# A change to a kernel

A Trainium2 kernel in raw Bass. Each change is traced through the code before it is run; then its result is given, and at the end why.

## The inputs

From the reference program:

~~~python
kernel_name = 'mk_seq_postln_d1_jaxref_r4_a786d5'
_drawn_inputs = setup_inputs
def setup_inputs(seed: int=0):
    np.random.seed(seed)
    _w = jnp.asarray
    def _L0_attn_setup():
        import jax, jax.numpy as jnp
        import numpy as np
        B, N, E, H = (2, 512, 256, 16)
        D = E // H
        LN_EPS = 1e-05
        key = jax.random.key(seed)
        k1, k2 = jax.random.split(key)
        x = jax.random.normal(k1, (B, N, E), dtype=jnp.float32)
        gamma = jnp.ones((E,), dtype=jnp.float32)
        beta = jnp.zeros((E,), dtype=jnp.float32)
        w_qkv = jax.random.normal(k2, (3 * E, E), dtype=jnp.float32) * E ** (-0.5)
        return {'x': x, 'gamma': gamma, 'beta': beta, 'w_qkv': w_qkv}
    _L0_attn_in = _L0_attn_setup()
    def _L0_ffn_setup():
        import jax, jax.numpy as jnp
        import numpy as np
        D_IN, D_HID = (256, 1024)
        def _ternary(key, shape):
            return jax.random.randint(key, shape, -1, 2).astype(jnp.float32)
        def _tlin(x, w, s):
            return jnp.einsum('bsi,oi->bso', x, w) * s
        key = jax.random.key(seed)
        ks = jax.random.split(key, 12)
        inv = lambda fan: 1.0 / np.sqrt(fan).astype(np.float32)
        return {'x': jax.random.normal(ks[0], (4, 512, D_IN), dtype=jnp.float32), 'w1_w': _ternary(ks[1], (D_HID, D_IN)), 'w1_s': jax.random.uniform(ks[2], (D_HID,), dtype=jnp.float32) * inv(D_IN), 'w2_w': _ternary(ks[3], (D_HID, D_IN)), 'w2_s': jax.random.uniform(ks[4], (D_HID,), dtype=jnp.float32) * inv(D_IN), 'h1_w': _ternary(ks[5], (D_HID, D_HID)), 'h1_s': jax.random.uniform(ks[6], (D_HID,), dtype=jnp.float32) * inv(D_HID), 'h2_w': _ternary(ks[7], (D_HID, D_HID)), 'h2_s': jax.random.uniform(ks[8], (D_HID,), dtype=jnp.float32) * inv(D_HID), 'w3_w': _ternary(ks[9], (D_IN, D_HID)), 'w3_s': jax.random.uniform(ks[10], (D_IN,), dtype=jnp.float32) * inv(D_HID)}
    _L0_ffn_in = _L0_ffn_setup()
    _d = {'L0_attn_x': _L0_attn_in['x'], 'L0_attn_gamma': _L0_attn_in['gamma'], 'L0_attn_beta': _L0_attn_in['beta'], 'L0_attn_w_qkv': _L0_attn_in['w_qkv'], 'L0_ffn_w1_w': _L0_ffn_in['w1_w'], 'L0_ffn_w1_s': _L0_ffn_in['w1_s'], 'L0_ffn_w2_w': _L0_ffn_in['w2_w'], 'L0_ffn_w2_s': _L0_ffn_in['w2_s'], 'L0_ffn_h1_w': _L0_ffn_in['h1_w'], 'L0_ffn_h1_s': _L0_ffn_in['h1_s'], 'L0_ffn_h2_w': _L0_ffn_in['h2_w'], 'L0_ffn_h2_s': _L0_ffn_in['h2_s'], 'L0_ffn_w3_w': _L0_ffn_in['w3_w'], 'L0_ffn_w3_s': _L0_ffn_in['w3_s']}
    _x0 = _d['L0_attn_x']
    _d['L0_attn_x'] = jax.random.normal(jax.random.fold_in(jax.random.key(seed), 1), (1, 4096, 256), dtype=_x0.dtype)
    del _x0
    return _d
def setup_inputs(seed=0):
    import zlib
    import numpy as np
    out = dict(_drawn_inputs(seed))
    spreads = {'L0_attn_gamma': (1.0, 0.2), 'L0_attn_beta': (0.0, 0.1)}
    factors = {'L0_ffn_w1_w': 8.0,
     'L0_ffn_w1_s': 8.0,
     'L0_ffn_w2_w': 8.0,
     'L0_ffn_w2_s': 8.0,
     'L0_ffn_h1_w': 8.0,
     'L0_ffn_h1_s': 8.0,
     'L0_ffn_h2_w': 8.0,
     'L0_ffn_h2_s': 8.0,
     'L0_ffn_w3_w': 8.0,
     'L0_ffn_w3_s': 8.0}
    for name, (base, spread) in spreads.items():
        noise = np.random.default_rng([zlib.crc32(name.encode()), seed]).standard_normal(out[name].shape)
        drawn = base * np.exp(spread * noise) if base else spread * noise
        out[name] = jnp.asarray(drawn.astype(out[name].dtype))
    for name, factor in factors.items():
        out[name] = (out[name] * factor).astype(out[name].dtype)
    return out
~~~

## The kernel

This version passes the check below. Parts that the changes do not touch are left out, as marked.

~~~python
import concourse.bass as bass
from concourse import mybir
from contextlib import ExitStack
fp32 = mybir.dt.float32
fp32r = mybir.dt.float32r
bf16 = mybir.dt.bfloat16
int32 = mybir.dt.int32
ALU = mybir.AluOpType
ACT = mybir.ActivationFunctionType
AX = mybir.AxisListType
S, E, H, FF = 4096, 256, 16, 1024
D = E // H
P = 128
EC, FC = E // P, FF // P
QB = 512
NJ = S // QB
TI = QB // P
G, GH = 4, 4
GE = GH * D
LOW_BITS = 12
WC = 2048
EPS = 1e-5
MASK = -1e30
VW = 32
ROWS = 4 * D
MROW = P - 2
NST, NMX, NPB = 3, 3, 2
AV_AFTER = 3
NQ = 4
def tiles_of(j):
    return TI * (j + 1)
TBASE = [sum(tiles_of(i) for i in range(j)) for j in range(NJ + 1)]
NT = TBASE[NJ]
def max_unit(j, n):
    h, rest = divmod(n, TI * (j + 1))
    i, c = divmod(rest, j + 1)
    return h, i, c, QB if c < j else P * (i + 1)
NEXT = NJ
def units_of(J):
    return GH * TI * (J % NJ + 1)
class Plan:
    def __init__(self, steps, preps, maxima, lead):
        self.steps, self.preps, self.maxima = steps, preps, maxima
        self.prep_at = {at: J for J, at in preps.items() if at}
        self.base = {J: sum(units_of(i) for i in maxima if i < J) for J in maxima}
        ahead = [(J, n) for J in maxima for n in range(units_of(J))]
        self.units, at = {}, 0
        for j in steps:
            T = tiles_of(j)
            goal = min(len(ahead), sum(1 for J, _ in ahead if J <= j + 1) + lead[j])
            first = NEXT_MAX_AT if j == NJ - 1 else 0
            begin, stop = at, T - 2 if T > 4 else T
            for t in range(T):
                upto = begin + (goal - begin) * max(0, min(t + 1, stop) - first) // (stop - first)
                self.units[j, t] = ahead[at:upto]
                at = upto
        self.rest = ahead[at:]
        self.misc = [(kind, J) for J in preps if not preps[J] for kind in ("qk", "v")]
        if not steps:
            self.misc += [("max", J) for J in maxima]
        for j in steps:
            for t in range(tiles_of(j)):
                if t == 0 and j > 0:
                    self.misc.append(("acc", j - 1))
                if (j, t) in self.prep_at:
                    self.misc += [("qk", self.prep_at[j, t]), ("v", self.prep_at[j, t])]
                self.misc += [("max", J) for J, n in self.units[j, t] if n == units_of(J) - 1]
        if steps:
            self.misc.append(("acc", NJ - 1))
    def prep_count(self, J):
        return 1 + list(self.preps).index(J)
    def max_count(self, J):
        return 1 + self.maxima.index(J)
    def stages(self, j, t):
        return self.prep_at.get((j, t)), self.units[j, t]
LEAD = [0, 8, 12, 16, 20, 24, 0, 0]
NEXT_MAX_AT = 14
WITHIN = {J: (J - 2, 1) for J in range(2, NJ)}
START = Plan([], {NEXT: None, NEXT + 1: None}, [NEXT], LEAD)
GROUP = Plan(range(NJ), {**WITHIN, NEXT: (NJ - 1, 6), NEXT + 1: (NJ - 1, 10)}, list(range(1, NEXT + 1)), LEAD)
LAST = Plan(range(NJ), WITHIN, list(range(1, NJ)), LEAD)
def block_kernel(nc, x, gamma, beta, wqkv, w1, s1, w2, s2, h1w, h1s, h2w, h2s, w3, s3, out):
    with ExitStack() as ctx:
        def sb(name, shape, dt=fp32):
            return ctx.enter_context(nc.sbuf_tensor(name, shape, dt))
        xres = sb("xres", [P, S // P, E])
        ident = sb("ident", [P, P])
        eps = sb("eps", [P, 1])
        low_bits = sb("low_bits", [1, 1], int32)
        banks = [ctx.enter_context(nc.psum_tensor(f"bank{i}", [P, 512], fp32)) for i in range(8)]
        with ExitStack() as own:
            def sba(name, shape, dt=fp32):
                return own.enter_context(nc.sbuf_tensor(name, shape, dt))
            xnT = sba("xnT", [P, EC, S])
            KS = sba("KS", [P, GH, S], fp32r)
            QS = sba("QS", [P, NQ, GH, QB], fp32r)
            V = sba("V", [P, S // P, GH, VW])
            qscale = sba("qscale", [P, 1])
            mask = sba("mask", [P, P], bf16)
            ident16 = sba("ident16", [P, P], bf16)
            normalise(nc, x, gamma, beta, xres, ident, eps, xnT, KS, QS, V, qscale, mask, ident16, banks)
            attend(nc, wqkv, xres, ident, xnT, KS, QS, V, qscale, mask, ident16, banks,
                   (w1, w2, h1w, h2w, w3), low_bits)
        inexact = nc.values_load(low_bits[0:1, 0:1], min_val=0, max_val=2 ** LOW_BITS - 1)
# ... lines 105 to 110 left out
def clear(nc, sems):
    for s in sems:
        nc.gpsimd.sem_clear(s)
    nc.all_engine_barrier()
def normalise(nc, x, gamma, beta, xres, ident, eps, xnT, KS, QS, V, qscale, mask, ident16, banks):
    with ExitStack() as ctx:
        def sem(name):
            return ctx.enter_context(nc.semaphore(name))
        def sb(name, shape, dt=fp32):
            return ctx.enter_context(nc.sbuf_tensor(name, shape, dt))
# ... lines 121 to 137 left out
        block = ctx.enter_context(nc.Block())
        @block.sync
        def _(sp):
            sp.dma_start(gb[:, 0, :], gamma).then_inc(const_load, 16)
            sp.dma_start(gb[:, 1, :], beta).then_inc(const_load, 16)
            for c in range(NJ):
                sp.dma_start(xres[:, TI * c:TI * (c + 1), :],
                             x[0, QB * c:QB * (c + 1), :].rearrange("(t p) e -> p t e", p=P)).then_inc(x_load[c], 16)
        @block.gpsimd
        def _(pool):
            pool.memset(ident[:, :], 0.0).then_inc(zeroed, 1)
            pool.memset(mask[:, :], 0.0).then_inc(zeroed, 1)
            pool.memset(eps[:, :], EPS).then_inc(consts, 1)
            pool.memset(qscale[:, :], float(D) ** -0.5).then_inc(zeroed, 1)
            pool.wait_ge(zeroed, 3)
            pool.affine_select(out=ident[:, :], in_=ident[:, :], compare_op=ALU.not_equal, fill=1.0, base=0,
                               pattern=[[-1, P]], channel_multiplier=1).then_inc(consts, 1)
            pool.affine_select(out=mask[:, :], in_=mask[:, :], compare_op=ALU.is_ge, fill=MASK, base=0,
                               pattern=[[-1, P]], channel_multiplier=1).then_inc(consts, 1)
            pool.affine_select(out=qscale[:, :], in_=qscale[:, :], compare_op=ALU.is_gt, fill=1.0, base=GE,
                               pattern=[[0, 1]], channel_multiplier=-1).then_inc(consts, 1)
            pool.memset(V[:, :, :, :], 0.0).then_inc(zeroed, 1)
            pool.wait_ge(zeroed, 4)
            pool.memset(V[:, :, :, D:D + 1], 1.0).then_inc(consts, 1)
            pool.wait_ge(consts, 5)
            pool.memset(KS[ROWS:P, :, :].bitcast(fp32), 0.0).then_inc(zeroed, 1)
            pool.wait_ge(zeroed, 5)
            pool.memset(QS[ROWS:P, :, :, :].bitcast(fp32), 0.0).then_inc(zeroed, 1)
            pool.wait_ge(zeroed, 6)
            low = KS[P - 32:P, :, :]
            pool.affine_select(out=low, in_=low.bitcast(fp32), compare_op=ALU.is_gt, fill=1.0, base=MROW - (P - 32),
                               pattern=[[0, GH], [0, S]], channel_multiplier=-1).then_inc(consts, 1)
        @block.scalar
        def _(act):
            act.wait_ge(const_load, 32)
            def deviation(c):
                act.wait_ge(stat_done, 2 * TI * (c + 1))
                act.activation(std[:, :, :], mv[:, :, 1:2], ACT.Sqrt, bias=eps[:, :]).then_inc(std_done, 1)
            act.wait_ge(consts, 1)
            deviation(0)
            for c in range(NJ):
                if c < NJ - 1:
                    deviation(c + 1)
                for f in range(EC):
                    act.wait_ge(xnt_ready, EC * c + f + 1)
                    act.activation(xnT[:, f, QB * c:QB * (c + 1)], banks[(EC * c + f) % 4][:, :], ACT.Identity,
                                   scale=gb[:, 0, f:f + 1], bias=gb[:, 1, f:f + 1]).then_inc(xnt_done, 1)
        @block.vector
        def _(dve):
            for c in range(NJ):
                base = 2 * TI * c
                dve.wait_ge(x_load[c], 16)
                for i in range(TI):
                    dve.bn_stats(stats[:, i, :], xres[:, TI * c + i, :]).then_inc(stat_done, 1)
                dve.wait_ge(stat_done, base + TI)
                for i in range(TI):
                    dve.bn_aggr(mv[:, i, :], stats[:, i, :]).then_inc(stat_done, 1)
                dve.wait_ge(std_done, c + 1)
                dve.reciprocal(rstd[:, :, :], std[:, :, :]).then_inc(rstd_done, 1)
                dve.wait_ge(rstd_done, c + 1)
                if c >= 2:
                    dve.wait_ge(xnt_ready, EC * (c - 1))
                for i in range(TI):
                    dve.tensor_scalar(xn[:, c % 2, i, :], xres[:, TI * c + i, :], mv[:, i, 0:1], rstd[:, i, :],
                                      ALU.subtract, ALU.mult).then_inc(xn_done, 1)
            dve.wait_ge(consts, 2)
            dve.tensor_copy(ident16[:, :], ident[:, :]).then_inc(cast_done, 1)
        @block.tensor
        def _(pe):
            pe.wait_ge(consts, 2)
            for c in range(NJ):
                pe.wait_ge(xn_done, TI * (c + 1))
                for f in range(EC):
                    n = EC * c + f
                    if n >= 4:
                        pe.wait_ge(xnt_done, n - 3)
                    for i in range(TI):
                        last = pe.transpose(banks[n % 4][:, P * i:P * (i + 1)],
                                            xn[:, c % 2, i, P * f:P * (f + 1)], ident[:, :])
                    last.then_inc(xnt_ready, 1)
def attend(nc, wqkv, xres, ident, xnT, KS, QS, V, qscale, mask, ident16, banks, ff_weights, low_bits):
    with ExitStack() as ctx:
        sems = []
        def sem(name):
            sems.append(ctx.enter_context(nc.semaphore(name)))
            return sems[-1]
        def sb(name, shape, dt=fp32):
            return ctx.enter_context(nc.sbuf_tensor(name, shape, dt))
        PR = sb("PR", [P, NPB, GH, QB])
        wg = sb("wg", [P, EC, 3 * GE])
        qk_hi = sb("qk_hi", [P, QB], fp32r)
        qk_lo = sb("qk_lo", [P, QB], fp32r)
        acc_sb = sb("acc_sb", [P, QB])
        pm = sb("pm", [P, GH * TI, NJ])
        rowmax = sb("rowmax", [P, GH * TI])
        mneg = sb("mneg", [P, 2, GH * TI], fp32r)
        mrow = sb("mrow", [2 * GH * TI, P], fp32r)
        recip = sb("recip", [P, TI, GH, 1])
        attn = sb("attn", [P, TI, GH, D])
        low_row = sb("low_row", [1, P])
        low_part = sb("low_part", [P, 1])
# ... lines 239 to 241 left out
        ST, MX, ACC, MISC = banks[0:NST], banks[NST:NST + NMX], banks[6], banks[7]
# ... lines 243 to 249 left out
        mx_ready = sem("mx_ready")
        mx_done = sem("mx_done")
        rowmax_done = sem("rowmax_done")
        mneg_hi = sem("mneg_hi")
        mneg_done = sem("mneg_done")
        mt_ready = sem("mt_ready")
        mrow_done = sem("mrow_done")
        max_stacked = sem("max_stacked")
        st_ready = sem("st_ready")
        exp_done = sem("exp_done")
        masked = sem("masked")
        av_done = sem("av_done")
        acc_done = sem("acc_done")
        at_ready = sem("at_ready")
        recip_done = sem("recip_done")
        attn_done = sem("attn_done")
        res_done = sem("res_done")
        first_chunk = sem("first_chunk")
        chunk_load = [sem(f"chunk_load{i}") for i in range(2)]
        or_done = sem("or_done")
        row_load = sem("row_load")
        def st_count(j, t, h):
            return GH * (TBASE[j] + t) + h + 1
        def st_bank(j, t, h):
            return ST[(st_count(j, t, h) - 1) % NST]
        def tile_count(j, t):
            return TBASE[j] + t + 1
        def weight_chunks():
            for w in ff_weights:
                r = WC // w.shape[1]
                for at in range(0, w.shape[0], P * r):
                    yield w[at:at + P * r, :].rearrange("(p r) f -> p (r f)", r=r).bitcast(int32)
        n_chunks = len(list(weight_chunks()))
        def program(g, plan):
            block = ctx_g.enter_context(nc.Block())
            @block.sync
            def _(sp):
                def load_weights():
                    if NJ - 1 in plan.preps:
                        sp.wait_ge(v_ready, plan.prep_count(NJ - 1))
                    sp.dma_start(wg[:, :, :], wqkv[bass.ds(g + 1, 1), :, :].rearrange("o p (c f) -> p (o c) f", c=EC))\
                      .then_inc(wg_load, 16)
                def stack(j, part, rows_q, rows_k):
                    for r in rows_q:
                        for h in range(GH):
                            sp.dma_start(QS[r * D:(r + 1) * D, j % NQ, h, :].bitcast(fp32),
                                         part[h * D:(h + 1) * D, :].bitcast(fp32)).then_inc(stacked, 16)
                    for r in rows_k:
                        for h in range(GH):
                            sp.dma_start(KS[r * D:(r + 1) * D, h, QB * j:QB * (j + 1)].bitcast(fp32),
                                         part[GE + h * D:GE + (h + 1) * D, :].bitcast(fp32)).then_inc(stacked, 16)
                def stack_block(J):
                    sp.wait_ge(hi_done, plan.prep_count(J))
                    stack(J % NJ, qk_hi, (0, 2), (0, 1))
                    sp.wait_ge(lo_done, plan.prep_count(J))
                    stack(J % NJ, qk_lo, (1, 3), (2, 3))
                def stack_max(J):
                    j = J % NJ
                    sp.wait_ge(mrow_done, plan.max_count(J))
                    for part in range(2):
                        sp.dma_start(QS[MROW + part:MROW + part + 1, j % NQ, :, :].bitcast(fp32),
                                     mrow[part * GH * TI:(part + 1) * GH * TI, :].bitcast(fp32)).then_inc(max_stacked, 16)
                if not plan.steps:
                    load_weights()
                    for J in plan.preps:
                        stack_block(J)
                    for J in plan.maxima:
                        stack_max(J)
                for j in plan.steps:
                    for t in range(tiles_of(j)):
                        if (j, t) == (NJ - 2, 0) and NEXT in plan.preps:
                            load_weights()
                        prepared, units = plan.stages(j, t)
                        if prepared:
                            stack_block(prepared)
                        for J, n in units:
                            if n == units_of(J) - 1:
                                stack_max(J)
                if plan is LAST:
                    sp.wait_ge(v_ready, plan.prep_count(NJ - 1))
                    for n, chunk in enumerate(weight_chunks()):
                        if n == 0:
                            sp.dma_start(ored, chunk).then_inc(first_chunk, 16)
                            continue
                        if n >= 3:
                            sp.wait_ge(or_done, n - 2)
                        sp.dma_start(chunks[n % 2], chunk).then_inc(chunk_load[n % 2], 16)
                    sp.wait_ge(or_done, n_chunks + 2)
                    sp.dma_start(low_row[:, :], low_part[:, :]).then_inc(row_load, 16)
                if NEXT in plan.preps:
                    sp.wait_ge(wg_load, 16)
                sp.wait_ge(stacked, 16 * 32 * len(plan.preps))
                sp.wait_ge(max_stacked, 32 * len(plan.maxima))
            @block.gpsimd
            def _(pool):
                for j in plan.steps:
                    for i in range(TI):
                        t = TI * j + i
                        pool.wait_ge(exp_done, st_count(j, t, GH - 1))
                        diag = PR[:, t % NPB, :, P * i:P * (i + 1)]
                        pool.affine_select(out=diag, in_=diag, compare_op=ALU.is_ge, fill=0.0, base=0,
                                           pattern=[[0, GH], [1, P]], channel_multiplier=-1).then_inc(masked, 1)
            @block.scalar
            def _(act):
                def prepare(J):
                    j, count = J % NJ, plan.prep_count(J)
                    act.wait_ge(qk_ready, count)
                    if count > 1:
                        act.wait_ge(stacked, 16 * 32 * (count - 1))
                    act.activation(qk_hi[:, :], MISC[:, :], ACT.Copy, scale=qscale[:, :]).then_inc(hi_done, 1)
                    act.wait_ge(v_ready, count)
                    act.activation(V[:, TI * j:TI * (j + 1), :, 0:D],
                                   MISC[:, 0:TI * GE].rearrange("p (i h d) -> p i h d", i=TI, h=GH),
                                   ACT.Copy).then_inc(v_done, 1)
                def copy_max(J):
                    count = plan.max_count(J)
                    act.wait_ge(mt_ready, count)
                    if count > 1:
                        act.wait_ge(max_stacked, 32 * (count - 1))
                    act.activation(mrow[:, :], MISC[0:2 * GH * TI, 0:P], ACT.Copy).then_inc(mrow_done, 1)
                def copy_acc(j):
                    act.wait_ge(av_done, tile_count(j, tiles_of(j) - 1))
                    if j >= 1:
                        act.wait_ge(at_ready, j)
                    act.activation(acc_sb[:, :], ACC[:, :], ACT.Copy).then_inc(acc_done, 1)
                if not plan.steps:
                    for J in plan.preps:
                        prepare(J)
                    for J in plan.maxima:
                        copy_max(J)
                for j in plan.steps:
                    for t in range(tiles_of(j)):
                        prepared, units = plan.stages(j, t)
                        off = max(0, P * (t - TI * j))
                        for h in range(GH):
                            act.wait_ge(st_ready, st_count(j, t, h))
                            if h == 0 and tile_count(j, t) > NPB:
                                act.wait_ge(av_done, tile_count(j, t) - NPB)
                            act.activation(PR[:, t % NPB, h, off:QB], st_bank(j, t, h)[:, off:QB], ACT.Exp)\
                               .then_inc(exp_done, 1)
                        if prepared:
                            prepare(prepared)
                        for J, n in units:
                            if n == units_of(J) - 1:
                                copy_max(J)
                    copy_acc(j)
            @block.vector
            def _(dve):
                def split(J):
                    count = plan.prep_count(J)
                    dve.wait_ge(hi_done, count)
                    if count > 1:
                        dve.wait_ge(stacked, 16 * 32 * (count - 1))
                    dve.scalar_tensor_tensor(out=qk_lo[:, :], in0=MISC[:, :], scalar=qscale[:, :],
                                             in1=qk_hi[:, :].bitcast(fp32), op0=ALU.mult, op1=ALU.subtract)\
                       .then_inc(lo_done, 1)
                def maximum(J, n):
                    h, i, c, width = max_unit(J % NJ, n)
                    v = plan.base[J] + n
                    dve.wait_ge(mx_ready, v + 1)
                    dve.reduce_max(pm[:, h * TI + i, c:c + 1], MX[v % NMX][:, 0:width], AX.X).then_inc(mx_done, 1)
                def row_maximum(J):
                    j, count = J % NJ, plan.max_count(J)
                    dve.wait_ge(mx_done, plan.base[J] + units_of(J))
                    dve.tensor_reduce(rowmax[:, :], pm[:, :, 0:j + 1], axis=AX.X, op=ALU.max).then_inc(rowmax_done, 1)
                    dve.wait_ge(rowmax_done, count)
                    if count > 1:
                        dve.wait_ge(mt_ready, count - 1)
                    dve.tensor_scalar(mneg[:, 0, :], rowmax[:, :], -1.0, None, ALU.mult).then_inc(mneg_hi, 1)
                    dve.wait_ge(mneg_hi, count)
                    dve.scalar_tensor_tensor(out=mneg[:, 1, :], in0=rowmax[:, :], scalar=-1.0,
                                             in1=mneg[:, 0, :].bitcast(fp32), op0=ALU.mult, op1=ALU.subtract)\
                       .then_inc(mneg_done, 1)
                def attention_out(j):
                    dve.wait_ge(at_ready, j + 1)
                    sums = MISC[:, :].rearrange("p (i h w) -> p i h w", i=TI, h=GH)
                    dve.reciprocal(recip[:, :, :, :], sums[:, :, :, D:D + 1]).then_inc(recip_done, 1)
                    dve.wait_ge(recip_done, j + 1)
                    dve.tensor_tensor(attn[:, :, :, :], sums[:, :, :, 0:D],
                                      recip[:, :, :, :].broadcast_to([P, TI, GH, D]), ALU.mult).then_inc(attn_done, 1)
                    dve.wait_ge(attn_done, j + 1)
                    own = xres[:, TI * j:TI * (j + 1), bass.ds(g * GE, GE)]
                    dve.tensor_tensor(own, own, attn[:, :, :, :].rearrange("p i h d -> p i (h d)"), ALU.add)\
                       .then_inc(res_done, 1)
                def test_weights():
# ... lines 435 to 440 left out
                    dve.wait_ge(or_done, n_chunks - 1)
                    dve.tensor_scalar(ored, ored, 2 ** LOW_BITS - 1, None, ALU.bitwise_and).then_inc(or_done, 1)
                    dve.wait_ge(or_done, n_chunks)
                    dve.tensor_reduce(low_max[:, :], ored, axis=AX.X, op=ALU.max).then_inc(or_done, 1)
                    dve.wait_ge(or_done, n_chunks + 1)
                    dve.tensor_copy(low_part[:, :], low_max[:, :]).then_inc(or_done, 1)
                    dve.wait_ge(row_load, 16)
                    dve.tensor_reduce(low_bits[:, :], low_row[:, :], axis=AX.X, op=ALU.max).then_inc(or_done, 1)
                    dve.wait_ge(or_done, n_chunks + 3)
                if not plan.steps:
                    for J in plan.preps:
                        split(J)
                    for J, n in plan.rest:
                        maximum(J, n)
                    for J in plan.maxima:
                        row_maximum(J)
                for j in plan.steps:
                    for t in range(tiles_of(j)):
                        prepared, units = plan.stages(j, t)
                        for J, n in units:
                            maximum(J, n)
                            if n == units_of(J) - 1:
                                row_maximum(J)
                        if t == 0 and j > 0:
                            attention_out(j - 1)
                        if prepared:
                            split(prepared)
                if plan is LAST:
                    test_weights()
                if plan.steps:
                    attention_out(NJ - 1)
            @block.tensor
            def _(pe):
                def misc_free(kind, j):
                    at = plan.misc.index((kind, j))
                    if at == 0:
                        return
                    kind, j = plan.misc[at - 1]
                    if kind == "qk":
                        pe.wait_ge(lo_done, plan.prep_count(j))
# ... lines 481 to 486 left out
                def project(J):
                    j = J % NJ
                    if J == NEXT:
                        pe.wait_ge(wg_load, 16)
                    misc_free("qk", J)
                    for c in range(EC):
                        last = pe.matmul(MISC[:, :], wg[:, c, 0:2 * GE], xnT[:, c, QB * j:QB * (j + 1)],
                                         start=(c == 0), stop=(c == EC - 1))
                    last.then_inc(qk_ready, 1)
                    misc_free("v", J)
                    for i in range(TI):
                        at = QB * j + P * i
                        for c in range(EC):
                            last = pe.matmul(MISC[:, GE * i:GE * (i + 1)], xnT[:, c, at:at + P],
                                             wg[:, c, 2 * GE:3 * GE], start=(c == 0), stop=(c == EC - 1))
                    last.then_inc(v_ready, 1)
                def maximum(J, n):
                    j = J % NJ
                    h, i, c, width = max_unit(j, n)
                    v = plan.base[J] + n
                    if n == 0 and J in plan.preps:
                        pe.wait_ge(stacked, 16 * 32 * plan.prep_count(J))
                    if v >= NMX:
                        pe.wait_ge(mx_done, v - NMX + 1)
                    diagonal = c == j
                    last = pe.matmul(MX[v % NMX][:, 0:width], QS[0:MROW, j % NQ, h, P * i:P * (i + 1)],
                                     KS[0:MROW, h, QB * c:QB * c + width], start=True, stop=not diagonal)
                    if diagonal:
                        last = pe.matmul(MX[v % NMX][:, width - P:width], ident16[:, :], mask[:, :],
                                         start=False, stop=True)
                    last.then_inc(mx_ready, 1)
                def transpose_max(J):
                    misc_free("max", J)
                    pe.wait_ge(mneg_done, plan.max_count(J))
                    pe.transpose(MISC[0:2 * GH * TI, 0:P], mneg[:, :, :].rearrange("p a n -> p (a n)").bitcast(fp32),
                                 ident[:, :]).then_inc(mt_ready, 1)
                def score(j, t, h):
                    off = max(0, P * (t - TI * j))
                    if t == 0 and h == 0 and j in plan.maxima:
                        pe.wait_ge(max_stacked, 32 * plan.max_count(j))
                    if st_count(j, t, h) > NST:
                        pe.wait_ge(exp_done, st_count(j, t, h) - NST)
                    pe.matmul(st_bank(j, t, h)[:, off:QB], KS[:, h, P * t:P * (t + 1)], QS[:, j % NQ, h, off:QB],
                              start=True, stop=True).then_inc(st_ready, 1)
                def product(j, t):
                    off = max(0, P * (t - TI * j))
                    if t == 0:
                        if j >= 1:
                            pe.wait_ge(acc_done, j)
                        if j in plan.preps:
                            pe.wait_ge(v_done, plan.prep_count(j))
                    if t >= TI * j:
                        pe.wait_ge(masked, t + 1)
                    pe.wait_ge(exp_done, st_count(j, t, GH - 1))
                    for h in range(GH):
                        last = pe.matmul(ACC[VW * h:VW * (h + 1), off:QB], V[:, t, h, :], PR[:, t % NPB, h, off:QB],
                                         start=(t == 0), stop=(t == tiles_of(j) - 1))
                    last.then_inc(av_done, 1)
                def transpose_acc(j):
                    misc_free("acc", j)
                    pe.wait_ge(acc_done, j + 1)
                    for i in range(TI):
                        last = pe.transpose(MISC[:, P * i:P * (i + 1)], acc_sb[:, P * i:P * (i + 1)], ident[:, :])
                    last.then_inc(at_ready, 1)
                if not plan.steps:
                    for J in plan.preps:
                        project(J)
                    for J, n in plan.rest:
                        maximum(J, n)
                    for J in plan.maxima:
                        transpose_max(J)
                for j in plan.steps:
                    for t in range(tiles_of(j)):
                        prepared, units = plan.stages(j, t)
                        for h in range(GH):
                            score(j, t, h)
                            for J, n in units[len(units) * h // GH:len(units) * (h + 1) // GH]:
                                maximum(J, n)
                            if h == AV_AFTER and t > 0:
                                product(j, t - 1)
                        if t == 0 and j > 0:
                            transpose_acc(j - 1)
                        if prepared:
                            project(prepared)
                        for J, n in units:
                            if n == units_of(J) - 1:
                                transpose_max(J)
                    product(j, tiles_of(j) - 1)
                if plan.steps:
                    transpose_acc(NJ - 1)
        with ExitStack() as ctx_g:
            program(-1, START)
        clear(nc, sems)
        with nc.Fori(0, G - 1) as g:
            with ExitStack() as ctx_g:
                program(g, GROUP)
            clear(nc, sems)
        with ExitStack() as ctx_g:
            program(G - 1, LAST)
def feed_forward_exact(nc, w1, s1, w2, s2, h1w, h1s, h2w, h2s, w3, s3, out, xres, ident, eps, banks):
    with ExitStack() as ctx:
        sems = []
        def sem(name, kept=False):
            s = ctx.enter_context(nc.semaphore("e_" + name))
            if not kept:
                sems.append(s)
            return s
        def sb(name, shape, dt=fp32):
            return ctx.enter_context(nc.sbuf_tensor("e_" + name, shape, dt))
        NB = 4
        NR, NTMP = 6, 4
        RING, TB = banks[0:NR], banks[6:8]
        UNITS = 3 * FC
        NS = 2 * TI
        NY = 3 * TI
# ... lines 602 to 607 left out
        s3_sb = sb("s3_sb", [P, E])
        x1T = sb("x1T", [P, 2, EC, QB], fp32r)
        hid = sb("hid", [P, 2, 2, FC, QB], fp32r)
        tmp = sb("tmp", [P, NTMP, QB])
        y = sb("y", [P, TI, E])
        stats = sb("stats", [P, TI, 6])
# ... lines 614 to 619 left out
        yrstd = sb("y_rstd_sb", [P, TI, 1])
        w_load = [sem(f"w_load{i}", kept=True) for i in range(5)]
        s_load = sem("s_load", kept=True)
        x1_stat = sem("x1_stat")
# ... lines 624 to 646 left out
        def program(b):
            block = ctx_b.enter_context(nc.Block())
            @block.sync
            def _(sp):
                for T in range(NB):
                    sp.wait_ge(o_done, T + 1)
                    sp.dma_start(out_v[bass.ds(NB * b + T, 1), :, :, :].rearrange("o p t e -> p (o t) e"),
                                 y[:, :, :]).then_inc(stored, 16)
                sp.wait_ge(stored, 16 * NB)
            @block.gpsimd
            def _(pool):
                pool.wait_ge(stored, 16 * NB)
            @block.scalar
            def _(act):
                def std_x1(T):
                    act.wait_ge(x1_stat, NS * (T + 1))
                    act.activation(std[:, :, :], mv[:, :, 1:2], ACT.Sqrt, bias=eps[:, :]).then_inc(x1_std, 1)
                def std_y(T):
                    act.wait_ge(y_stat, NY * (T + 1))
                    act.activation(ystd[:, :, :], ymv[:, :, 1:2], ACT.Sqrt, bias=eps[:, :]).then_inc(y_std, 1)
                def copy_x1T(T):
                    for f in range(EC):
                        act.wait_ge(x1t_ready, EC * T + f + 1)
                        act.activation(x1T[:, 0, f, :], TB[f][:, :], ACT.Copy).then_inc(x1t_hi, 1)
                def gated_hi(T, o):
                    act.wait_ge(glu_done, FC * T + o + 1)
                    act.activation(hid[:, T % 2, 0, o, :], tmp[:, unit(T, o) % NTMP, :], ACT.Copy).then_inc(hi_done, 1)
                def tmp_free(u):
                    if u >= NTMP:
                        act.wait_ge(parts_done, u - NTMP + 1)
                std_x1(0)
                copy_x1T(0)
                for T in range(NB):
                    for o in range(FC):
                        act.wait_ge(glu_ready, FC * T + o + 1)
                        tmp_free(unit(T, o))
                        act.activation(tmp[:, unit(T, o) % NTMP, :], RING[2 * (o % 3)][:, :], ACT.Silu,
                                       scale=s_sb[:, 0, o:o + 1]).then_inc(silu_done, 1)
                        if o > 0:
                            gated_hi(T, o - 1)
                    gated_hi(T, FC - 1)
                    for n in range(2 * FC):
                        u = unit(T, FC + n)
                        act.wait_ge(hid_ready, 2 * FC * T + n + 1)
                        tmp_free(u)
                        act.activation(tmp[:, u % NTMP, :], RING[(4 + n) % NR][:, :], ACT.Gelu,
                                       scale=s_sb[:, 2 + n // FC, n % FC:n % FC + 1]).then_inc(gelu_done, 1)
                        if n == 4:
                            if T > 0:
                                std_y(T - 1)
                            if T < NB - 1:
                                std_x1(T + 1)
                    if T < NB - 1:
                        copy_x1T(T + 1)
                std_y(NB - 1)
# ... lines 702 to 843 left out
        with ExitStack() as ctx_l:
            block = ctx_l.enter_context(nc.Block())
            @block.sync
            def _(sp):
                for v, s in enumerate((s1, s2, h1s, h2s)):
                    sp.dma_start(s_sb[:, v, :], s).then_inc(s_load, 16)
                sp.dma_start(s3_sb[:, :], s3.rearrange("(o e) -> o e", o=1).broadcast_to([P, E])).then_inc(s_load, 16)
                sp.wait_ge(s_load, 16 * 5)
            @block.gpsimd
            def _(pool):
                for n, (dst, src) in enumerate(((w1_sb, w1), (w2_sb, w2), (h1_sb, h1w), (h2_sb, h2w), (w3_sb, w3))):
                    pool.dma_start(dst[:, :, :], src.rearrange("(c p) f -> p c f", p=P)).then_inc(w_load[n], 16)
                for n in range(5):
                    pool.wait_ge(w_load[n], 16)
        out_v = out.rearrange("o (b t p) e -> b p (o t) e", p=P, t=TI)
        with nc.Fori(0, NJ // NB) as b:
# ... lines 860 to 862 left out
def feed_forward(nc, w1, s1, w2, s2, h1w, h1s, h2w, h2s, w3, s3, out, xres, ident, eps, banks):
    with ExitStack() as ctx:
        sems = []
        def sem(name, kept=False):
            s = ctx.enter_context(nc.semaphore(name))
            if not kept:
                sems.append(s)
            return s
        def sb(name, shape, dt=fp32):
            return ctx.enter_context(nc.sbuf_tensor(name, shape, dt))
# ... lines 873 to 893 left out
        NR = 6
        RING, TB = banks[0:NR], banks[6:8]
        NS, NY = 2 * TI, 3 * TI
# ... lines 897 to 919 left out
            def _(sp):
                for T in range(2):
                    sp.wait_ge(o_done, T + 1)
                    sp.dma_start(out_v[bass.ds(2 * b + T, 1), :, :, :].rearrange("o p t e -> p (o t) e"),
                                 o_sb[:, T, :, :]).then_inc(stored, 16)
                sp.wait_ge(stored, 32)
            @block.scalar
            def _(act):
                def copy_x1T(T):
                    for f in range(EC):
                        act.wait_ge(x1t_ready, EC * T + f + 1)
                        act.activation(x1T[:, T, f, :], TB[f][:, :], ACT.Copy).then_inc(x1t_done, 1)
                def std_x1(T):
                    act.wait_ge(x1_stat, NS * (T + 1))
                    act.activation(std[:, :, :], mv[:, :, 1:2], ACT.Sqrt, bias=eps[:, :]).then_inc(x1_std, 1)
                def std_y(T):
                    act.wait_ge(y_stat, NY * (T + 1))
                    act.activation(ystd[:, :, :], ymv[:, :, 1:2], ACT.Sqrt, bias=eps[:, :]).then_inc(y_std, 1)
                std_x1(0)
                copy_x1T(0)
                for T in range(2):
                    for o in range(FC):
                        n = FC * T + o
                        act.wait_ge(glu_ready, n + 1)
                        if n >= 2:
                            act.wait_ge(glu_done, n - 1)
                        act.activation(gate[:, n % 2, :], RING[2 * (o % 3)][:, :], ACT.Silu,
                                       scale=s_sb[:, 0, o:o + 1]).then_inc(silu_done, 1)
                    if T == 0:
                        std_x1(1)
                    else:
                        std_y(0)
                    for layer in range(2):
                        for o in range(FC):
                            n = FC * layer + o
                            act.wait_ge(hid_ready, 2 * FC * T + n + 1)
                            if T == 1 and layer == 1 and o == 0:
                                act.wait_ge(y_ready, TI)
                            act.activation(hid[:, layer + 1, o, :], RING[(4 + n) % NR][:, :], ACT.Gelu,
                                           scale=s_sb[:, 2 + layer, o:o + 1]).then_inc(gelu_done, 1)
                    if T == 0:
                        copy_x1T(1)
                    else:
                        std_y(1)
# ... lines 964 to 1063 left out
            def _(sp):
                for v, s in enumerate((s1, s2, h1s, h2s)):
                    sp.dma_start(s_sb[:, v, :], s).then_inc(s_load, 16)
                sp.dma_start(s3_sb[:, :], s3.rearrange("(o e) -> o e", o=1).broadcast_to([P, E])).then_inc(s_load, 16)
                for n, (dst, src) in enumerate(((w1_sb, w1), (w2_sb, w2), (h1_sb, h1w), (h2_sb, h2w), (w3_sb, w3))):
                    sp.dma_start(dst[:, :, :], src.rearrange("(c p) f -> p c f", p=P)).then_inc(w_load[n], 16)
                sp.wait_ge(s_load, 16 * 5)
                for n in range(5):
                    sp.wait_ge(w_load[n], 16)
# ... lines 1073 to 1077 left out
_OUTS = [((1, S, E), "float32")]
def kernel(**inputs):
# ... lines 1080 to 1085 left out
    def by_chunk(v):
        return _np.asarray(v).reshape(-1, P).T
# ... lines 1088 to 1098 left out
    for name, a in laid.items():
        a = _np.ascontiguousarray(a)
        arrays[f"in_{name}_dram"] = a
        args.append(nc.dram_tensor(f"in_{name}_dram", a.shape, _mybir.dt.from_np(a.dtype), kind="ExternalInput").ap())
    for i, (shape, dtype) in enumerate(_OUTS):
        args.append(nc.dram_tensor(f"out_{i}_dram", shape, _mybir.dt.from_np(_np.dtype(dtype)), kind="ExternalOutput").ap())
# ... lines 1105 to 1108 left out
~~~

## The check

Each version is built for the chip and then run in the instruction-level simulator with its race detector on. The run must end, and the outputs must be finite and agree with the reference within bounds. A version can fail by a data race, a semaphore race, a deadlock, NaN or inf, wrong values, a read of memory that it has not written, or a refusal by the build. The simulator fills memory that was never written with NaN and refuses most reads of bytes that still belong to an earlier tile.

## Change 1, to the kernel above

~~~diff
--- before.py
+++ after.py
@@ -49,7 +49,7 @@
             T = tiles_of(j)
             goal = min(len(ahead), sum(1 for J, _ in ahead if J <= j + 1) + lead[j])
             first = NEXT_MAX_AT if j == NJ - 1 else 0
-            begin, stop = at, T - 2 if T > 4 else T
+            begin, stop = at, T if lead[j] else T - 2
             for t in range(T):
                 upto = begin + (goal - begin) * max(0, min(t + 1, stop) - first) // (stop - first)
                 self.units[j, t] = ahead[at:upto]
@@ -60,7 +60,7 @@
             self.misc += [("max", J) for J in maxima]
         for j in steps:
             for t in range(tiles_of(j)):
-                if t == 0 and j > 0:
+                if t == ACC_AT and j > 0:
                     self.misc.append(("acc", j - 1))
                 if (j, t) in self.prep_at:
                     self.misc += [("qk", self.prep_at[j, t]), ("v", self.prep_at[j, t])]
@@ -73,12 +73,14 @@
         return 1 + self.maxima.index(J)
     def stages(self, j, t):
         return self.prep_at.get((j, t)), self.units[j, t]
-LEAD = [0, 8, 12, 16, 20, 24, 0, 0]
-NEXT_MAX_AT = 14
-WITHIN = {J: (J - 2, 1) for J in range(2, NJ)}
-START = Plan([], {NEXT: None, NEXT + 1: None}, [NEXT], LEAD)
-GROUP = Plan(range(NJ), {**WITHIN, NEXT: (NJ - 1, 6), NEXT + 1: (NJ - 1, 10)}, list(range(1, NEXT + 1)), LEAD)
-LAST = Plan(range(NJ), WITHIN, list(range(1, NJ)), LEAD)
+ACC_AT = 1
+LEAD = [20, 10, 8, 8, 8, 8, 0, GH * TI * 3]
+NEXT_MAX_AT = 11
+WITHIN = {J: (J - 3, 2) for J in range(3, NJ)}
+START = Plan([], {NEXT: None, NEXT + 1: None, NEXT + 2: None}, [NEXT, NEXT + 1], LEAD)
+GROUP = Plan(range(NJ), {**WITHIN, NEXT: (NJ - 1, 5), NEXT + 1: (NJ - 1, 9), NEXT + 2: (NJ - 1, 13)},
+             list(range(2, NEXT + 2)), LEAD)
+LAST = Plan(range(NJ), WITHIN, list(range(2, NJ)), LEAD)
 def block_kernel(nc, x, gamma, beta, wqkv, w1, s1, w2, s2, h1w, h1s, h2w, h2s, w3, s3, out):
     with ExitStack() as ctx:
         def sb(name, shape, dt=fp32):
@@ -257,7 +259,6 @@
         max_stacked = sem("max_stacked")
         st_ready = sem("st_ready")
         exp_done = sem("exp_done")
-        masked = sem("masked")
         av_done = sem("av_done")
         acc_done = sem("acc_done")
         at_ready = sem("at_ready")
@@ -270,8 +271,14 @@
         row_load = sem("row_load")
         def st_count(j, t, h):
             return GH * (TBASE[j] + t) + h + 1
+        before_last = GH * TBASE[NJ - 1]
+        ST_LAST = [ST[(before_last + s) % NST] for s in range(NST)] + [MX[0]]
         def st_bank(j, t, h):
-            return ST[(st_count(j, t, h) - 1) % NST]
+            n = st_count(j, t, h) - 1
+            return ST_LAST[(n - before_last) % len(ST_LAST)] if j == NJ - 1 else ST[n % NST]
+        def mx_bank(plan, J, n):
+            v = plan.base[J] + n
+            return MX[1 + v % (NMX - 1)] if plan.steps and J >= NEXT else MX[v % NMX]
         def tile_count(j, t):
             return TBASE[j] + t + 1
         def weight_chunks():
@@ -317,7 +324,7 @@
                         stack_max(J)
                 for j in plan.steps:
                     for t in range(tiles_of(j)):
-                        if (j, t) == (NJ - 2, 0) and NEXT in plan.preps:
+                        if (j, t) == (NJ - 3, 0) and NEXT in plan.preps:
                             load_weights()
                         prepared, units = plan.stages(j, t)
                         if prepared:
@@ -340,15 +347,6 @@
                     sp.wait_ge(wg_load, 16)
                 sp.wait_ge(stacked, 16 * 32 * len(plan.preps))
                 sp.wait_ge(max_stacked, 32 * len(plan.maxima))
-            @block.gpsimd
-            def _(pool):
-                for j in plan.steps:
-                    for i in range(TI):
-                        t = TI * j + i
-                        pool.wait_ge(exp_done, st_count(j, t, GH - 1))
-                        diag = PR[:, t % NPB, :, P * i:P * (i + 1)]
-                        pool.affine_select(out=diag, in_=diag, compare_op=ALU.is_ge, fill=0.0, base=0,
-                                           pattern=[[0, GH], [1, P]], channel_multiplier=-1).then_inc(masked, 1)
             @block.scalar
             def _(act):
                 def prepare(J):
@@ -389,10 +387,13 @@
                                .then_inc(exp_done, 1)
                         if prepared:
                             prepare(prepared)
+                        if t == 0 and j > 0:
+                            copy_acc(j - 1)
                         for J, n in units:
                             if n == units_of(J) - 1:
                                 copy_max(J)
-                    copy_acc(j)
+                if plan.steps:
+                    copy_acc(NJ - 1)
             @block.vector
             def _(dve):
                 def split(J):
@@ -407,7 +408,8 @@
                     h, i, c, width = max_unit(J % NJ, n)
                     v = plan.base[J] + n
                     dve.wait_ge(mx_ready, v + 1)
-                    dve.reduce_max(pm[:, h * TI + i, c:c + 1], MX[v % NMX][:, 0:width], AX.X).then_inc(mx_done, 1)
+                    dve.reduce_max(pm[:, h * TI + i, c:c + 1], mx_bank(plan, J, n)[:, 0:width], AX.X)\
+                       .then_inc(mx_done, 1)
                 def row_maximum(J):
                     j, count = J % NJ, plan.max_count(J)
                     dve.wait_ge(mx_done, plan.base[J] + units_of(J))
@@ -452,8 +454,8 @@
                         split(J)
                     for J, n in plan.rest:
                         maximum(J, n)
-                    for J in plan.maxima:
-                        row_maximum(J)
+                        if n == units_of(J) - 1:
+                            row_maximum(J)
                 for j in plan.steps:
                     for t in range(tiles_of(j)):
                         prepared, units = plan.stages(j, t)
@@ -461,7 +463,7 @@
                             maximum(J, n)
                             if n == units_of(J) - 1:
                                 row_maximum(J)
-                        if t == 0 and j > 0:
+                        if t == ACC_AT and j > 0:
                             attention_out(j - 1)
                         if prepared:
                             split(prepared)
@@ -506,13 +508,16 @@
                     v = plan.base[J] + n
                     if n == 0 and J in plan.preps:
                         pe.wait_ge(stacked, 16 * 32 * plan.prep_count(J))
-                    if v >= NMX:
+                    if plan.steps and J >= NEXT:
+                        pe.wait_ge(mx_done, v if n == 0 and J == NEXT else v - NMX + 2)
+                    elif v >= NMX:
                         pe.wait_ge(mx_done, v - NMX + 1)
                     diagonal = c == j
-                    last = pe.matmul(MX[v % NMX][:, 0:width], QS[0:MROW, j % NQ, h, P * i:P * (i + 1)],
+                    bank = mx_bank(plan, J, n)
+                    last = pe.matmul(bank[:, 0:width], QS[0:MROW, j % NQ, h, P * i:P * (i + 1)],
                                      KS[0:MROW, h, QB * c:QB * c + width], start=True, stop=not diagonal)
                     if diagonal:
-                        last = pe.matmul(MX[v % NMX][:, width - P:width], ident16[:, :], mask[:, :],
+                        last = pe.matmul(bank[:, width - P:width], ident16[:, :], mask[:, :],
                                          start=False, stop=True)
                     last.then_inc(mx_ready, 1)
                 def transpose_max(J):
@@ -524,10 +529,20 @@
                     off = max(0, P * (t - TI * j))
                     if t == 0 and h == 0 and j in plan.maxima:
                         pe.wait_ge(max_stacked, 32 * plan.max_count(j))
-                    if st_count(j, t, h) > NST:
-                        pe.wait_ge(exp_done, st_count(j, t, h) - NST)
-                    pe.matmul(st_bank(j, t, h)[:, off:QB], KS[:, h, P * t:P * (t + 1)], QS[:, j % NQ, h, off:QB],
-                              start=True, stop=True).then_inc(st_ready, 1)
+                    count = st_count(j, t, h)
+                    if count == before_last + NST + 1:
+                        pe.wait_ge(mx_done, plan.base[NJ - 1] + units_of(NJ - 1))
+                    elif count > before_last + NST:
+                        pe.wait_ge(exp_done, count - NST - 1)
+                    elif count > NST:
+                        pe.wait_ge(exp_done, count - NST)
+                    diagonal = t >= TI * j
+                    last = pe.matmul(st_bank(j, t, h)[:, off:QB], KS[:, h, P * t:P * (t + 1)],
+                                     QS[:, j % NQ, h, off:QB], start=True, stop=not diagonal)
+                    if diagonal:
+                        last = pe.matmul(st_bank(j, t, h)[:, off:off + P], mask[:, :], ident16[:, :],
+                                         start=False, stop=True)
+                    last.then_inc(st_ready, 1)
                 def product(j, t):
                     off = max(0, P * (t - TI * j))
                     if t == 0:
@@ -535,8 +550,6 @@
                             pe.wait_ge(acc_done, j)
                         if j in plan.preps:
                             pe.wait_ge(v_done, plan.prep_count(j))
-                    if t >= TI * j:
-                        pe.wait_ge(masked, t + 1)
                     pe.wait_ge(exp_done, st_count(j, t, GH - 1))
                     for h in range(GH):
                         last = pe.matmul(ACC[VW * h:VW * (h + 1), off:QB], V[:, t, h, :], PR[:, t % NPB, h, off:QB],
@@ -553,8 +566,9 @@
                         project(J)
                     for J, n in plan.rest:
                         maximum(J, n)
-                    for J in plan.maxima:
-                        transpose_max(J)
+                        if n == units_of(J) - 1:
+                            transpose_max(J)
+                last_tile = None
                 for j in plan.steps:
                     for t in range(tiles_of(j)):
                         prepared, units = plan.stages(j, t)
@@ -562,17 +576,18 @@
                             score(j, t, h)
                             for J, n in units[len(units) * h // GH:len(units) * (h + 1) // GH]:
                                 maximum(J, n)
-                            if h == AV_AFTER and t > 0:
-                                product(j, t - 1)
-                        if t == 0 and j > 0:
+                            if h == AV_AFTER and last_tile:
+                                product(*last_tile)
+                        last_tile = j, t
+                        if t == ACC_AT and j > 0:
                             transpose_acc(j - 1)
                         if prepared:
                             project(prepared)
                         for J, n in units:
                             if n == units_of(J) - 1:
                                 transpose_max(J)
-                    product(j, tiles_of(j) - 1)
                 if plan.steps:
+                    product(*last_tile)
                     transpose_acc(NJ - 1)
         with ExitStack() as ctx_g:
             program(-1, START)
~~~

### Trace

1. The hunks in order.
 - Plan: `stop` becomes `T if lead[j] else T - 2`; the `("acc", j-1)` MISC entry moves to `t == ACC_AT`, which is 1.
 - Constants: new `LEAD`, `NEXT_MAX_AT = 11`, preps three steps ahead, START with three preps and two maxima, maxima from 2.
 - Semaphore `masked` and the gpsimd block are removed.
 - `ST_LAST`, `mx_bank`: step 7 scores rotate over four banks including `MX[0]`; next-group maxima use `MX[1]`, `MX[2]`.
 - `load_weights` moves to (5,0).
 - `copy_acc(j-1)` moves to after the exps of (j,0).
 - DVE and PE: `row_maximum` and `transpose_max` go inline in START; `attention_out` and `transpose_acc` move to t = 1.
 - `score`: mask matmul on diagonal tiles, new bank waits.
 - `product` of a step's last tile is deferred to (j+1,0), h = 3.

2. Unit schedule. In GROUP `ahead` holds J=2..9 with 48, 64, 80, 96, 112, 128, 16, 32 units, 576 in all.
 - Step 0 goal: 0+20. Step 1: 48+10=58. Step 2: 112+8=120. Step 5: 400+8. Step 6: 528. Step 7: min(576, 544+48)=576, so nothing stays in `rest`.
 - Does any J reach n=0 before its prep? J=3 starts in step 1 and is prepared at (0,2); J=7 starts in step 5 and is prepared at (4,2). J=8 starts at (7,11) since 48*1//21=2, after (7,5). J=9 starts at t=18, after (7,9).
 - J=2 is not in `plan.preps`; START or the preceding GROUP prepared it as 10, and their sync block ends on `sp.wait_ge(stacked, 16 * 32 * len(plan.preps))`. Every n=0 thus follows its data.

3. Are maxima ready for the scores? Steps 0 and 1 are not in GROUP's maxima; the previous program computed 8 and 9 and waited `max_stacked, 32 * len(plan.maxima)`. Step 2 waits for count 1, produced at (1,5): 38*6//8=28 units, 20+28=48. J=7 ends at (6,25). No score waits on work placed later in the PE program.

4. QS has four slots. Prep J=j+3 at (j,2) overwrites slot (j-1)%4. The stacking DMAs wait `hi_done`/`lo_done`, which follow `qk_ready` of a project issued after all scores of step j-1; the Trainium skill's TensorE page states that matmuls complete in program order, so those reads are over. At step 7 (slot 3 live), preps 8, 9, 10 fill slots 0, 1, 2, last read in steps 4, 5, 6.

5. KS and V during step 7. Prep 8 at t=5 replaces tiles 0..3; prep 9 at t=9 replaces 4..7; prep 10 at t=13 replaces 8..11.
 - The closest V reader for prep 10 is product(7,11), issued at t=12. At t=13 product(7,12) precedes project(10). The V copy waits `v_ready`.
 - J=8 maxima read key chunk 0, and J=9 chunks 0 and 1. These writes are ordered after the old readers.

6. `wg`: the reload at (5,0) waits `v_ready` for `prep_count(7)`=5, whose project is at (4,2). Project(8) waits `wg_load` 16. Prep counts are 3→1 … 7→5, 8→6, 9→7, 10→8, matching PE order. The `stacked` total remains 8*512.

7. Score banks in step 7. `before_last` = 4*112 = 448, and 448%3=1, so `ST_LAST` = [ST1, ST2, ST0, MX0].
 - Count 449 uses ST1, last used by count 446; it waits `exp_done` 446. Count 451 waits 448, for ST0.
 - Count 452 uses MX0 and waits `mx_done` base[7]+units = 400+128 = 528, so all earlier maxima have been read.
 - Count 453 returns to ST1 and waits `exp_done` 449. A middle count, 500, waits 496, its own bank's last user. LAST has the same base[7], so the same numbers hold.

8. Next-group maxima: v=528 waits 528, bank MX1. v=529 waits 528, MX2. v=530 waits 529, that is unit 528 on MX1. At J=9, v=544 waits 543, and unit 542 held the same bank. The DVE reads through the same `mx_bank`. START has empty `steps`, so both sides use `v % 3`. No overlap remains.

9. Mask: is the orientation right? `mask[p,f]` keeps 0 where p-f>=0 and is MASK where f>p, so rows are queries. `matmul(out, mask, ident16)` gives mask.T, with keys on partitions and queries on the free axis: MASK where key > query. That equals the removed `affine_select`, which kept f-p>=0.
 - Operands are bf16 SBUF, written by `normalise` before this block. -1e30 is finite in bf16, and zero times it is zero. The output lies within `off:QB` just written, with `start=False`, so it accumulates. The maxima path already adds a bf16 mask over a sub-range of an fp32r product.
 - Exp of about -1e30 gives 0, as the activation page describes for exp far negative.
 - The `st_ready` increment sits on `last`, so the ACT read follows the mask.

10. Removed block: its wait was `exp_done`, and product waited on `masked`. Product keeps `exp_done, st_count(j, t, GH - 1)`, which now covers the masked exps. PR reuse keeps `av_done, tile_count - NPB`.

11. Can the deferred product deadlock? At (j,0) PE issues four scores; exp(j,0,0) needs `av_done` of tile (j-1,last-1), issued at h=3 of the preceding tile. PE then issues product(j-1,last), whose exps are done. ACT finishes the (j,0) exps, then `copy_acc(j-1)` on that product. It also waits `at_ready` j-1, from transpose_acc(j-2) at (j-1,1).
 - At (j,1), product(j,0) waits `acc_done` j, from that copy, so ACC is not overwritten early. Exp(j,1,0) needs `av_done` of (j-1,last), already issued. No cycle appears.

12. MISC order. Plan lists acc at t=1, then prep, then max; PE calls transpose_acc, project, transpose_max in that order. GROUP starts with qk3 at (0,2), then step 1 has acc0 at t=1 and qk4 at t=2. The DVE runs `attention_out` at t=1 and `split` at t=2. At (7,31) max9 precedes acc7 in both. Part of `misc_free` is left out; the printed list agrees with its callers.

13. START: the misc list is qk8, v8, qk9, v9, qk10, v10, max8, max9. PE does 16 units, transpose_max(8), 32 units, transpose_max(9); the DVE does row_maximum(8) before the units of 9, so `pm` is read before reuse. The second `mneg` write waits `mt_ready` 1. Base[9]=16, so its row maximum waits 48. The tail counts match: 3*512 stacked and 64 max_stacked.

14. LAST: SP waits `v_ready` 5, which is its last project, before the weight chunks. The buffers' definitions are left out, but the wait still covers the last projection. The final product, `copy_acc(7)` and `transpose_acc(7)` agree on 144 tiles and `acc_done` 8.

15. Weighing: no fault was found. The riskiest new access is the score in `MX[0]`, closed by `pe.wait_ge(mx_done, plan.base[NJ - 1] + units_of(NJ - 1))` and by later maxima avoiding that bank. The forecast is a pass, with residual doubt in the omitted `misc_free` lines.

Verdict before the run: it passes the check (chance of passing: 88 in 100).

### Result

The version passed the check.

## Why change 1 passed

A near version deadlocked:

~~~text
DeadlockException: Deadlock detected!
simulate(): machine quiescent with 59 timeline(s) still parked — deadlock:
  core 0 I-1148: parked on SemWait { wait: SyncWait { sync_type: semaphore, id: 133, ant_name: Some("st_ready"), wait_mode: sem_ge_imm, wait_value: Some(2), wait_reg: None }, receive_overhead_ns: 8 }
  core 0 I-2527: parked on SemWait { wait: SyncWait { sync_type: semaphore, id: 125, ant_name: Some("mx_ready"), wait_mode: sem_ge_imm, wait_value: Some(1), wait_reg: None }, receive_overhead_ns: 7 }
[cut]
~~~

From that version to this one:

~~~diff
--- before.py
+++ after.py
@@ -77,7 +77,8 @@
 LEAD = [20, 10, 8, 8, 8, 8, 0, GH * TI * 3]
 NEXT_MAX_AT = 11
-WITHIN = {J: (J - 2, 2) for J in range(2, NJ)}
-START = Plan([], {NEXT: None, NEXT + 1: None}, [NEXT, NEXT + 1], LEAD)
-GROUP = Plan(range(NJ), {**WITHIN, NEXT: (NJ - 1, 5), NEXT + 1: (NJ - 1, 9)}, list(range(2, NEXT + 2)), LEAD)
+WITHIN = {J: (J - 3, 2) for J in range(3, NJ)}
+START = Plan([], {NEXT: None, NEXT + 1: None, NEXT + 2: None}, [NEXT, NEXT + 1], LEAD)
+GROUP = Plan(range(NJ), {**WITHIN, NEXT: (NJ - 1, 5), NEXT + 1: (NJ - 1, 9), NEXT + 2: (NJ - 1, 13)},
+             list(range(2, NEXT + 2)), LEAD)
 LAST = Plan(range(NJ), WITHIN, list(range(2, NJ)), LEAD)
 def block_kernel(nc, x, gamma, beta, wqkv, w1, s1, w2, s2, h1w, h1s, h2w, h2s, w3, s3, out):
@@ -324,5 +325,5 @@
                 for j in plan.steps:
                     for t in range(tiles_of(j)):
-                        if (j, t) == (NJ - 2, 0) and NEXT in plan.preps:
+                        if (j, t) == (NJ - 3, 0) and NEXT in plan.preps:
                             load_weights()
                         prepared, units = plan.stages(j, t)
~~~

The easiest place to break is the first tile of `GROUP`. `LEAD[0]` = 20 puts units of J=2 in step 0; `units[0, 0]` holds 20*1//4 = 5. After `score(0, 0, 0)` the tensor queue takes `maximum(2, 0)`, which executes `pe.wait_ge(stacked, 16 * 32 * plan.prep_count(J))` if J=2 is in `plan.preps`.

In the near version `WITHIN` gave J=2 the place (0, 2). The wait for 512 therefore stood ahead of `project(2)` on the same in-order queue, the project that begins the chain ending in those `stacked` increments. Only one score had been issued, so ScalarE likely is the party at `st_ready` 2 (h=1) and VectorE likely the one at `mx_ready` 1. Both values match exactly; the message does not name the engines.

The passing line is `WITHIN = {J: (J - 3, 2) for J in range(3, NJ)}` with `NEXT + 2` prepared in `START` and at (7, 13). J=2 then arrives from the preceding program, whose sync block ends with `sp.wait_ge(stacked, 16 * 32 * len(plan.preps))`, and the guard `J in plan.preps` skips the wait. J=3 first appears at (1, 6), after its prep at (0, 2).

The kernel before the change was protected by `LEAD[0]` = 0: step 0 then held only the 32 units of J=1, which was not in `plan.preps` and came from the preceding program, and J=2 first appeared in step 1, after its prep at (0, 1). The deciding rule, program order against a wait, comes from the code.

The trace in hindsight. The forecast was right. Step 2 decided it: 20 units in step 0, J=2 absent from `plan.preps` and supplied as 10 by the program before. That supply is exactly what the near version lacked. Recounted and agreeing: 576 units, base[7] = 400, 528 before `MX[0]` is taken, J=8 from t=11 and J=9 from t=18, 448 % 3 = 1, and 144 tiles. Step 2 tested J=2, 3, 7, 8 and 9 only; J=4, 5 and 6 start in steps 2, 3 and 4, each after a prep one step earlier. Step 12 leaned on the left-out part of `misc_free`, and step 14 on left-out buffer definitions; the pass settles both for the simulator, while the chip was not run.

To carry over. When a lookahead schedule pulls work earlier, find for each item the first slot where it waits on prepared data and check that whatever part of the preparation that same in-order queue issues is issued earlier on it, or in the preceding program.
